# A change to a kernel

A Trainium2 kernel in raw Bass. Each change is traced through the code before it is run; then its result is given, and at the end why.

## The inputs

From the reference program:

~~~python
kernel_name = 'mk_dlrm_tower_d1_rec_r8_039e06'
~~~

The reference program's inputs, by name, type and shape:

~~~text
dense_ctx: float32 [512, 16]
ids: int32 [512, 32]
tbl_0: float32 [125000, 64]
tbl_1: float32 [1000, 64]
tbl_2: float32 [1250, 64]
tbl_3: float32 [125000, 64]
tbl_4: float32 [12500, 64]
tbl_5: float32 [1000, 64]
tbl_6: float32 [1000, 64]
tbl_7: float32 [1250, 64]
tbl_8: float32 [12500, 64]
tbl_9: float32 [1250, 64]
tbl_10: float32 [1250, 64]
tbl_11: float32 [125000, 64]
tbl_12: float32 [1250, 64]
tbl_13: float32 [1250, 64]
tbl_14: float32 [1000, 64]
tbl_15: float32 [1250, 64]
tbl_16: float32 [12500, 64]
tbl_17: float32 [1000, 64]
tbl_18: float32 [1000, 64]
tbl_19: float32 [1250, 64]
tbl_20: float32 [1000, 64]
tbl_21: float32 [12500, 64]
tbl_22: float32 [1250, 64]
tbl_23: float32 [12500, 64]
tbl_24: float32 [12500, 64]
tbl_25: float32 [1250, 64]
tbl_26: float32 [1250, 64]
tbl_27: float32 [1000, 64]
tbl_28: float32 [12500, 64]
tbl_29: float32 [1250, 64]
tbl_30: float32 [1250, 64]
tbl_31: float32 [1000, 64]
W_top1: float32 [272, 512]
b_top1: float32 [512]
W_top2: float32 [512, 256]
b_top2: float32 [256]
W_top3: float32 [256, 1]
L0_rec_W0: float32 [128, 1024]
L0_rec_b0: float32 [128]
L0_rec_W1: float32 [128, 4096]
L0_rec_b1: float32 [128]
~~~

## The kernel

This version passes the check below.

~~~python
from contextlib import ExitStack
import numpy as np
import concourse.bass as bass
from concourse import mybir
B, F, DE, H = 512, 32, 64, 128
P = 128
NC = B // P
HF = F // 2
NS = HF // 2
NX = HF * HF
NBK = 2 * NS
BW = HF + 4
NP = NBK * BW
NQ = 4
CW = NP // NQ
TB = HF + 1
NT = NBK // NQ * TB
NN = NT + 1
BP = P // 2
KB = 4
NK = BP // KB
NJ = NK // 2
KP = 2 * KB
XW = HF + NS
PPS = 2
F1, F2 = 512, 256
DC = 16
NG = 4
NDT = (NN + 3) // 4
VORDER = [*[("cross", m) for m in range(HF, F)], *[("near", m) for m in range(HF)],
          *[("near", m) for m in range(HF, F)], *[("cross", m) for m in range(HF)]]
V_BY_DVE = (24, 26, 28, 30, 48, 50, 52, 54)
X_BEHIND_V = {25: 0, 48: 1, 63: 2}
DORDER = (*range(9, 17), *range(9), 17)
D_BY_DVE = (9, 11, 13, 15, 17)
WARM = 10
XPAIR = {1: 0, 3: 1, 5: 2}
TILES = {1: (5, 4, 4, 4, 4, 4), 2: (5, 5, 5, 5, 5, 5), 3: (5, 5, 5, 5, 5, 5)}
AHEAD, BEHIND = (40, 35, 35), 12
XFIELDS = F // NG
LAYER = {6: "h1", 7: "h2"}
def bank_uses():
    uses = [(("x", 0, g), 4 + g % 2) for g in range(NG)]
    later = []
    for c in range(NC):
        for j in range(NJ):
            if c and j in LAYER:
                later.append((LAYER[j], c - 1, 0))
            if c < NC - 1 and j in XPAIR:
                later.append(("x", c + 1, XPAIR[j]))
        if c:
            later.append(("y", c - 1, 0))
        if c < NC - 1:
            later.append(("x", c + 1, NG - 1))
    return uses + [(use, 4 + i % 2) for i, use in enumerate(later)]
def build(nc, ids, tables, near_a, near_b, cross_a, cross_b, w1t, w0z, b0, b1, ctxt, wt1, bt1, wt2, bt2, wt3, out):
    f32, i32 = mybir.dt.float32, mybir.dt.int32
    ALU, ACT = mybir.AluOpType, mybir.ActivationFunctionType
    with ExitStack() as ctx:
        def sb(name, shape, dt=f32):
            return ctx.enter_context(nc.sbuf_tensor(name, shape, dt))
        def sem(name):
            return ctx.enter_context(nc.semaphore(name))
        xt_n, u_n = BP * 2 * XW, CW * P
        U_AT = 2 * xt_n
        D_AT = U_AT + u_n
        MAIN_N = U_AT + 2 * u_n
        main = sb("main", [P, MAIN_N])
        XT = main[:, 0:U_AT].rearrange("p (c b m) -> p c b m", c=2, m=2 * XW)
        U = main[:, U_AT:MAIN_N].rearrange("p (c n h b) -> p c n h b", c=2, h=2, b=BP)
        W1T = main[:, U_AT:U_AT + F * H].rearrange("p (m o) -> p m o", m=F)
        near_at = U_AT + F * H
        NEAR, NEAR_B = [main[:, near_at + i * NQ * NN:near_at + (i + 1) * NQ * NN].rearrange("p (q n) -> p q n", q=NQ)
                        for i in range(2)]
        cross_at = near_at + 2 * NQ * NN
        CROSS, CROSS_B = [main[:, cross_at + i * NX:cross_at + (i + 1) * NX] for i in range(2)]
        assert cross_at + 2 * NX <= D_AT and NN <= CW
        D = main[:, D_AT:D_AT + NN * P].rearrange("p (n q m) -> p n q m", q=NQ, m=F)
        coef = sb("coef", [P, NN * H])
        DT = coef[:, :].rearrange("p (n o) -> p n o", o=H)
        FX = coef[:, 0:F * NX].rearrange("p (m n) -> p m n", m=F)
        def in_main(at, dims):
            return bass.AP(main[:, 0:1].tensor, at, [[MAIN_N, P]] + dims)
        def in_fx(at, dims):
            return bass.AP(coef[:, 0:1].tensor, at, [[NN * H, P]] + dims)
        PP = sb("PP", [P, PPS, KP, NP])
        W0Z = sb("W0Z", [P, 8, H])
        ZT = sb("ZT", [P, 2, P])
        XG = sb("XG", [P, F, DE])
        WT1, WT1C, WT2 = sb("WT1", [P, 2, F1]), sb("WT1C", [P, F1]), sb("WT2", [P, 4, F2])
        H1, H2, Y = sb("H1", [P, 4, P]), sb("H2", [P, 2, P]), sb("Y", [1, B])
        CTX = sb("CTX", [P, B])
        ident = sb("ident", [P, P])
        idx = sb("idx", [P, NC, F], i32)
        b0s, b1s = sb("b0s", [P, 1]), sb("b1s", [P, 1])
        b64 = sb("b64", [P, 2])
        bt1s, bt2s, wt3s = sb("bt1s", [P, 4]), sb("bt2s", [P, 2]), sb("wt3s", [P, 2])
        psum = ctx.enter_context(nc.psum_tensor("psum", [P, 8, 512], f32))
        bank = [psum[:, i, :] for i in range(8)]
        XP = bank[7][:, 0:KP * F].rearrange("p (b m) -> p b m", m=F)
        def in_xp(at, dims):
            return bass.AP(psum[:, 0, 0:1].tensor, 7 * 512 + at, [[8 * 512, P]] + dims)
        ids_in, cross_in, near_in, small_in = sem("ids_in"), sem("cross_in"), sem("near_in"), sem("small_in")
        w1_in = [sem(f"w1_in{i}") for i in range(8)]
        w0z_in, mlp_in = sem("w0z_in"), sem("mlp_in")
        id_zero, id_done = sem("id_zero"), sem("id_done")
        gathered = [sem(f"gathered{i}") for i in range(NG)]
        zeroed, padded = sem("zeroed"), sem("padded")
        cross_sum, near_sum, b_sum = sem("cross_sum"), sem("near_sum"), sem("b_sum")
        v_mm, v_act, v_dve = sem("v_mm"), sem("v_act"), sem("v_dve")
        moved = sem("moved")
        dt_mm, dt_act, dt_dve = sem("dt_mm"), sem("dt_act"), sem("dt_dve")
        pair_act = sem("pair_act")
        x_mm, x_act, x_dve = sem("x_mm"), sem("x_act"), sem("x_dve")
        xt_full = sem("xt_full")
        pp_ready, e_ready, xp_ready = sem("pp_ready"), sem("e_ready"), sem("xp_ready")
        t_mm, u_ev = sem("t_mm"), sem("u_ev")
        z_mm, z_ev = sem("z_mm"), sem("z_ev")
        h1_mm, h1_ev, h2_mm, h2_ev = sem("h1_mm"), sem("h1_ev"), sem("h2_mm"), sem("h2_ev")
        y_mm, y_ev, out_done = sem("y_mm"), sem("y_ev"), sem("out_done")
        pair_uses = bank_uses()
        pair_bank, pair_out, pair_before, last_use, layers_out = {}, {}, {}, {}, 0
        for use, to in pair_uses:
            pair_bank[use] = to
            if use[0] == "x":
                _, c, g = use
                pair_out[use] = [(x_act, NG * c + g + 1)]
                if c or g == NG - 1:
                    pair_out[use].append((x_dve, NG * (c - 1) + g + 2))
            else:
                layers_out += 1
                pair_out[use] = [(pair_act, layers_out)]
            if to in last_use:
                pair_before[use] = last_use[to]
            last_use[to] = use
        def x_out(engine, copy, c, g, p):
            engine.wait_ge(x_mm, NG * c + g + 1)
            src = bank[pair_bank["x", c, g]][BP * p:BP * p + BP, :].rearrange("d (i b) -> d b i", i=4)
            at = NS + XFIELDS * g + p
            for h in range(2):
                rows = slice(BP * h, BP * h + BP)
                last = copy(XT[rows, c % 2, :, at:at + XFIELDS - 1:2], src[:, rows, :])
            return last
        def wait_v(engine, n):
            dve_has = len([i for i in V_BY_DVE if i < n])
            engine.wait_ge(v_act, n - dve_has)
            if dve_has:
                engine.wait_ge(v_dve, dve_has)
        def wait_out(engine, use):
            for done, count in pair_out[use]:
                engine.wait_ge(done, count)
        def v_out(copy, n):
            what, m = VORDER[n]
            src = bank[n % 4]
            if what == "near":
                return copy(D[:, :, :, m].rearrange("p n q -> p q n"),
                            src[:, 0:NQ * NN].rearrange("p (q n) -> p q n", q=NQ))
            if m < HF:
                return copy(FX[:, m, :], src[:, 0:NX])
            return copy(FX[:, m, :].rearrange("p (j a) -> p a j", a=HF), src[:, 0:NX].rearrange("p (a j) -> p a j", a=HF))
        def coefficient_slot(n):
            return coef[:, 4 * n * H:min(4 * n + 4, NN) * H]
        block = ctx.enter_context(nc.Block())
        @block.sync
        def _(sp):
            sp.dma_start(idx[:, :, :], ids).then_inc(ids_in, 16)
            sp.dma_start(CROSS, cross_a).then_inc(cross_in, 16)
            sp.dma_start(CROSS_B, cross_b).then_inc(cross_in, 16)
            for i in (4, 5, 6, 7, 0, 1, 2, 3):
                sp.dma_start(W1T[:, 4 * i:4 * i + 4, :], w1t[:, 4 * i:4 * i + 4, :]).then_inc(w1_in[i], 16)
            sp.dma_start(W0Z[:, :, :], w0z).then_inc(w0z_in, 16)
            sp.dma_start(WT1[:, :, :], wt1[0:2 * P, :].rearrange("(k p) n -> p k n", p=P)).then_inc(mlp_in, 16)
            sp.wait_ge(padded, 2)
            sp.dma_start(WT1C[0:DC, :], wt1[2 * P:, :]).then_inc(mlp_in, 16)
            sp.dma_start(WT2[:, :, :], wt2.rearrange("(k p) n -> p k n", p=P)).then_inc(mlp_in, 16)
            sp.wait_ge(y_ev, 1)
            sp.dma_start(out.rearrange("b o -> o b"), Y[:, :]).then_inc(out_done, 16)
            sp.wait_ge(out_done, 16)
        @block.gpsimd
        def _(pool):
            pool.memset(ident[:, :], 0.0).then_inc(id_zero, 1)
            pool.wait_ge(id_zero, 1)
            pool.affine_select(out=ident[:, :], in_=ident[:, :], compare_op=ALU.not_equal, fill=1.0, base=0,
                               pattern=[[-1, P]], channel_multiplier=1).then_inc(id_done, 1)
            pool.wait_ge(ids_in, 16)
            for c in range(NC):
                for f in range(F):
                    g = f // XFIELDS
                    if c and f % XFIELDS == 0:
                        pool.wait_ge(gathered[g], 16 * XFIELDS * c)
                        pool.wait_ge(x_mm, NG * (c - 1) + g + 1)
                    pool.indirect_dma_start(
                        out=XG[:, f, :], out_offset=None, in_=tables[f],
                        in_offset=bass.IndirectOffsetOnAxis(ap=idx[:, c, f:f + 1], axis=0),
                    ).then_inc(gathered[g], 16)
        @block.vector
        def _(dve):
            v = nc.vector
            v.memset(CTX[:, :], 0.0).then_inc(padded, 1)
            v.memset(WT1C[:, :], 0.0).then_inc(padded, 1)
            dve.wait_ge(cross_in, 32)
            v.tensor_tensor(CROSS, CROSS, CROSS_B, ALU.add).then_inc(cross_sum, 1)
            ends = PP[:, :, :, :].rearrange("p s b (n w) -> p (s b) n w", w=BW)
            v.memset(ends[:, :, 0:1, BW - 1], 1.0).then_inc(zeroed, 1)
            v.memset(ends[:, :, 1:NBK, BW - 1], 0.0).then_inc(zeroed, 1)
            v.memset(NEAR[:, 1:NQ, NT:NN], 0.0).then_inc(zeroed, 1)
            dve.wait_ge(near_in, 48)
            other, other_b = [t[:, 0, 0:NT].rearrange("p (g n) -> p g n", g=2)[:, :, HF:] for t in (NEAR, NEAR_B)]
            v.tensor_tensor(other, other, other_b, ALU.add).then_inc(near_sum, 1)
            v.tensor_tensor(NEAR[:, 1:, 0:NT], NEAR[:, 1:, 0:NT], NEAR_B[:, 1:, 0:NT], ALU.add).then_inc(near_sum, 1)
            dve.wait_ge(small_in, 96)
            v.tensor_scalar_mul(b64[:, 0:1], b0s[:, :], float(DE)).then_inc(b_sum, 1)
            v.tensor_scalar_mul(b64[:, 1:2], b1s[:, :], float(DE)).then_inc(b_sum, 1)
            def move(half, second, f0, f1):
                m0, base = (0, HF * NX) if half else (HF, 0)
                turn = 1 if half else -1
                for s in range(1 if second else 0, NS):
                    start = f0 - turn * s if second else f0
                    wrap = (-turn * s) % HF
                    cuts = {start % HF, (start + f1 - f0 - 1) % HF + 1, wrap, 0, HF}
                    cuts = sorted(cuts)
                    for j0, j1 in zip(cuts, cuts[1:]):
                        field = (j0 + turn * s) % HF if second else j0
                        if not f0 <= field < f1:
                            continue
                        q, n = s // 2, (2 * half + s % 2) * TB + j0
                        d = in_main(D_AT + n * P + q * F + m0, [[P, j1 - j0], [1, HF]])
                        other = (j0 + turn * s) % HF
                        off = base + (other * NX + j0 * HF if second else j0 * NX + other * HF)
                        last = v.tensor_tensor(d, d, in_fx(off, [[NX + HF, j1 - j0], [1, HF]]), ALU.add)
                if f0 <= (NS if second else 0) < f1:
                    d = in_main(D_AT + (2 * half * TB + HF) * P + m0, [[F, NQ], [TB * P, 2], [1, HF]])
                    off = base + (NS * NX if second else NS * HF)
                    last = v.tensor_tensor(d, d, in_fx(off, [[2 * (NX + HF), NQ], [NX + HF, 2], [1, HF]]), ALU.add)
                last.then_inc(moved, 1)
            def coefficients_out(i):
                dve.wait_ge(dt_mm, i + 1)
                slot = coefficient_slot(DORDER[i])
                v.tensor_copy(slot, bank[i % 4][:, 0:slot.shape[1]]).then_inc(dt_dve, 1)
            def v_copies(n0, n1):
                for n in V_BY_DVE:
                    if n0 <= n < n1:
                        dve.wait_ge(v_mm, n + 1)
                        v_out(v.tensor_copy, n).then_inc(v_dve, 1)
            v_copies(0, F)
            wait_v(dve, F)
            move(1, False, 0, HF)
            dve.wait_ge(moved, 1)
            move(1, True, 0, HF)
            v_copies(F, 2 * F)
            wait_v(dve, 2 * F - NS)
            move(0, False, 0, NS)
            dve.wait_ge(moved, 3)
            move(0, True, 0, NS)
            wait_v(dve, 2 * F)
            dve.wait_ge(moved, 4)
            move(0, False, NS, HF)
            dve.wait_ge(moved, 5)
            move(0, True, NS, HF)
            for i in D_BY_DVE:
                coefficients_out(i)
            def repeat(c, b0, b1):
                if b0 == 0:
                    wait_out(dve, ("x", c, NG - 1))
                at = (c % 2) * xt_n + b0 * 2 * XW
                v.tensor_copy(in_main(at, [[2 * XW, b1 - b0], [NS + F, 2], [1, NS]]),
                              in_main(at + HF, [[2 * XW, b1 - b0], [NS, 2], [1, NS]])).then_inc(xt_full, 1)
                dve.wait_ge(xt_full, 2 * c + (1 if b0 == 0 else 2))
            def products(c, j):
                n = NJ * c + j
                if n >= PPS:
                    dve.wait_ge(t_mm, 2 * (n - PPS + 1))
                dve.wait_ge(xp_ready, n + 1)
                pp = PP[:, n % PPS].rearrange("p b (s w) -> p b s w", w=BW)
                parts = 1 if j else 2
                nb = KP // parts
                for i in range(parts):
                    lo = nb * i
                    x0 = (c % 2) * xt_n + (KP * j + lo) * 2 * XW + NS
                    for g in range(2):
                        at = x0 + g * HF
                        v.tensor_tensor(pp[:, lo:lo + nb, g * NS:(g + 1) * NS, 0:HF],
                                        in_xp(lo * F + g * HF, [[F, nb], [0, NS], [1, HF]]),
                                        in_main(at, [[2 * XW, nb], [2 * g - 1, NS], [1, HF]]), ALU.mult)
                    x = XT[:, c % 2, KP * j + lo:KP * j + lo + nb, NS:NS + F].rearrange("p b (g m) -> p b g m", g=2)
                    v.tensor_tensor(pp[:, lo:lo + nb, :, HF].rearrange("p b (g m) -> p b g m", g=2),
                                    XP[:, lo:lo + nb, :].rearrange("p b (g m) -> p b g m", g=2)[:, :, :, 0:NS],
                                    x[:, :, :, NS:HF], ALU.mult).then_inc(pp_ready, 2 // parts)
            for c in range(NC):
                x_out(dve, v.tensor_copy, c, NG - 1, 1).then_inc(x_dve, 1)
                repeat(c, 0, KP)
                for j in range(NJ):
                    products(c, j)
                    if j == 0:
                        repeat(c, KP, BP)
                    if c < NC - 1 and j - 2 in XPAIR:
                        x_out(dve, v.tensor_copy, c + 1, XPAIR[j - 2], 1).then_inc(x_dve, 1)
            for k in (1, 3):
                dve.wait_ge(h1_mm, 4 * (NC - 1) + k + 1)
                v.tensor_scalar(H1[:, k, :], bank[k][:, 0:P], bt1s[:, k:k + 1], 0.0, ALU.add, ALU.max).then_inc(h1_ev, 1)
            dve.wait_ge(h2_mm, 2 * NC)
            v.tensor_scalar(H2[:, 1, :], bank[5][:, 0:P], bt2s[:, 1:2], 0.0, ALU.add, ALU.max).then_inc(h2_ev, 1)
        @block.scalar
        def _(act):
            a = nc.scalar
            def copy(dst, src):
                return a.activation(dst, src, ACT.Copy)
            for dst, src in ((NEAR[:, :, 0:NT], near_a), (NEAR_B[:, :, 0:NT], near_b), (NEAR[:, 0, NT:NN], b0)):
                act.dma_start(dst, src).then_inc(near_in, 16)
            for dst, src in ((b0s[:, :], b0), (b1s[:, :], b1), (bt1s[:, :], bt1), (bt2s[:, :], bt2), (wt3s[:, :], wt3)):
                act.dma_start(dst, src).then_inc(small_in, 16)
            act.wait_ge(padded, 2)
            act.dma_start(CTX[0:DC, :], ctxt).then_inc(small_in, 16)
            for n in range(2 * F):
                if n not in V_BY_DVE:
                    act.wait_ge(v_mm, n + 1)
                    v_out(copy, n).then_inc(v_act, 1)
                if n in X_BEHIND_V:
                    x_out(act, copy, 0, X_BEHIND_V[n], 0)
                    x_out(act, copy, 0, X_BEHIND_V[n], 1).then_inc(x_act, 1)
            for i, n in enumerate(DORDER):
                if i not in D_BY_DVE:
                    act.wait_ge(dt_mm, i + 1)
                    slot = coefficient_slot(n)
                    copy(slot, bank[i % 4][:, 0:slot.shape[1]]).then_inc(dt_act, 1)
            def x_copy(n):
                c, j = divmod(n, NJ)
                wait_out(act, ("x", c, NG - 1))
                act.wait_ge(x_mm, NG * (c + 1))
                if n:
                    act.wait_ge(pp_ready, 2 * n)
                copy(XP, XT[:, c % 2, KP * j:KP * j + KP, NS:NS + F]).then_inc(xp_ready, 1)
            def e_columns(n):
                c, j = divmod(n, NJ)
                wait_out(act, ("x", c, NG - 1))
                if n >= PPS:
                    act.wait_ge(t_mm, 2 * (n - PPS + 1))
                copy(PP[:, n % PPS].rearrange("p b (s w) -> p b s w", w=BW)[:, :, :, HF + 1:HF + 3],
                     XT[:, c % 2, KP * j:KP * j + KP, NS:NS + F].rearrange("p b (s w) -> p b s w", w=2)).then_inc(e_ready, 1)
            x_out(act, copy, 0, NG - 1, 0).then_inc(x_act, 1)
            x_copy(0)
            e_columns(0)
            e_columns(1)
            x_copy(1)
            act.wait_ge(b_sum, 2)
            def moments_out(c, k):
                n = NK * c + k
                act.wait_ge(t_mm, n + 1)
                if c == 1 and k == 0:
                    act.wait_ge(dt_mm, NDT)
                if c >= 2 and k == 0:
                    act.wait_ge(z_mm, c - 1)
                copy(U[:, c % 2, :, :, KB * k:KB * k + KB].rearrange("p n h i -> p h n i"),
                     psum[:, 2 * (n % 2):2 * (n % 2) + 2, 0:KB * CW].rearrange("p h (i n) -> p h n i", i=KB)).then_inc(u_ev, 1)
            def z_out(c):
                act.wait_ge(z_mm, c + 1)
                a.activation(ZT[:, 1, :], bank[6][:, 0:P], ACT.Identity, bias=b64[:, 1:2]).then_inc(z_ev, 1)
                a.activation(ZT[:, 0, :], bank[6][:, P:2 * P], ACT.Identity, bias=b64[:, 0:1]).then_inc(z_ev, 1)
            def layer_out(c, layer):
                src = bank[pair_bank[layer, c, 0]]
                if layer == "h1":
                    act.wait_ge(h1_mm, 4 * (c + 1))
                    for k in range(4):
                        last = a.activation(H1[:, k, :], src[:, k * P:k * P + P], ACT.Relu, bias=bt1s[:, k:k + 1])
                elif layer == "h2":
                    act.wait_ge(h2_mm, 2 * (c + 1))
                    for n in range(2):
                        last = a.activation(H2[:, n, :], src[:, n * P:n * P + P], ACT.Relu, bias=bt2s[:, n:n + 1])
                else:
                    act.wait_ge(y_mm, c + 1)
                    last = copy(Y[:, P * c:P * c + P], src[0:1, 0:P])
                last.then_inc(pair_act, 1)
            for c in range(NC):
                for j in range(NJ):
                    moments_out(c, 2 * j)
                    moments_out(c, 2 * j + 1)
                    if j < NJ - 2:
                        x_copy(NJ * c + j + 2)
                        e_columns(NJ * c + j + 2)
                    if c and j in LAYER:
                        layer_out(c - 1, LAYER[j])
                    if c and j == 5:
                        z_out(c - 1)
                    if c < NC - 1 and j in XPAIR:
                        x_out(act, copy, c + 1, XPAIR[j], 0).then_inc(x_act, 1)
                if c:
                    layer_out(c - 1, "y")
                if c < NC - 1:
                    x_out(act, copy, c + 1, NG - 1, 0).then_inc(x_act, 1)
                    x_copy(NJ * (c + 1))
                    e_columns(NJ * (c + 1))
                    e_columns(NJ * (c + 1) + 1)
                    x_copy(NJ * (c + 1) + 1)
            z_out(NC - 1)
            for k in (0, 2):
                act.wait_ge(h1_mm, 4 * (NC - 1) + k + 1)
                a.activation(H1[:, k, :], bank[k][:, 0:P], ACT.Relu, bias=bt1s[:, k:k + 1]).then_inc(h1_ev, 1)
            act.wait_ge(h2_mm, 2 * (NC - 1) + 1)
            a.activation(H2[:, 0, :], bank[4][:, 0:P], ACT.Relu, bias=bt2s[:, 0:1]).then_inc(h2_ev, 1)
            act.wait_ge(y_mm, NC)
            copy(Y[:, B - P:B], bank[6][0:1, 0:P]).then_inc(y_ev, 1)
        @block.tensor
        def _(pe):
            mm, transpose = nc.tensor.matmul, nc.tensor.transpose
            pe.wait_ge(id_done, 1)
            for _ in range(WARM):
                mm(bank[7][:, 0:P], ident[:, :], ident[:, :], start=True, stop=True)
            def x_group(c, g):
                pe.wait_ge(gathered[g], 16 * XFIELDS * (c + 1))
                if (use := ("x", c, g)) in pair_before:
                    wait_out(pe, pair_before[use])
                for i in range(4):
                    f = XFIELDS * g + 2 * i
                    last = transpose(bank[pair_bank[use]][:, i * P:(i + 1) * P],
                                     XG[:, f:f + 2, :].rearrange("p f d -> p (f d)"), ident[:, :])
                last.then_inc(x_mm, 1)
            for n, (what, m) in enumerate(VORDER):
                if n == 0:
                    pe.wait_ge(cross_sum, 1)
                if n == HF:
                    pe.wait_ge(near_sum, 2)
                    pe.wait_ge(zeroed, 3)
                if n < F and m % 4 == 0:
                    pe.wait_ge(w1_in[m // 4], 16)
                if n >= 4:
                    wait_v(pe, n - 3)
                pairs = CROSS if what == "cross" else NEAR.rearrange("p q n -> p (q n)")
                mm(bank[n % 4][:, 0:pairs.shape[1]], W1T[:, m, :], pairs, start=True, stop=True).then_inc(v_mm, 1)
                if n in X_BEHIND_V:
                    x_group(0, X_BEHIND_V[n])
            def wait_coefficients(i):
                dve_has = len([k for k in D_BY_DVE if k < i])
                pe.wait_ge(dt_act, i - dve_has)
                if dve_has:
                    pe.wait_ge(dt_dve, dve_has)
            for i, n in enumerate(DORDER):
                if i == 0:
                    wait_v(pe, 2 * F)
                    pe.wait_ge(moved, 2)
                if n == 0:
                    pe.wait_ge(moved, 6)
                if i >= 4:
                    wait_coefficients(i - 3)
                for k in range(min(4, NN - 4 * n)):
                    last = transpose(bank[i % 4][:, k * P:(k + 1) * P], D[:, 4 * n + k].rearrange("p q m -> p (q m)"), ident[:, :])
                last.then_inc(dt_mm, 1)
            x_group(0, NG - 1)
            def moments(c, k):
                n = NK * c + k
                pe.wait_ge(pp_ready, n + 1)
                if k % 2 == 0:
                    pe.wait_ge(e_ready, n // 2 + 1)
                if n == 0:
                    wait_coefficients(NDT)
                if n >= 2:
                    pe.wait_ge(u_ev, n - 1)
                for i in range(KB):
                    for q in range(NQ):
                        for h in range(2):
                            lo = BP * h
                            pp = PP[lo:lo + BP, n // 2 % PPS, k % 2 * KB + i, :].rearrange("p (g w) -> p g w", g=2)
                            last = mm(bank[2 * (n % 2) + h][F * q:F * q + F, i * CW:i * CW + CW],
                                      XT[lo:lo + BP, c % 2, KB * k + i, NS:NS + F],
                                      pp[:, :, q * 2 * BW:(q + 1) * 2 * BW], start=True, stop=True)
                last.then_inc(t_mm, 1)
            def contract(c):
                if c:
                    pe.wait_ge(z_ev, 2 * c)
                z1, z0 = bank[6][:, 0:P], bank[6][:, P:2 * P]
                pe.wait_ge(u_ev, NK * (c + 1))
                if c == 0:
                    pe.wait_ge(w0z_in, 16)
                for n in range(8):
                    mm(z0, W0Z[:, n, :], U[:, c % 2, n // 2 * BW + TB + n % 2].rearrange("p h b -> p (h b)"),
                       start=n == 0, stop=n == 7)
                    yield
                for n in range(NN):
                    at = n // TB * BW + n % TB if n < NT else BW - 1
                    last = mm(z1, DT[:, n, :], U[:, c % 2, at].rearrange("p h b -> p (h b)"), start=n == 0, stop=n == NN - 1)
                    if n == NN - 1:
                        last.then_inc(z_mm, 1)
                    yield
            def context(c, k, to):
                mm(to, WT1C[:, k * P:k * P + P], CTX[:, P * c:P * c + P], start=True, stop=False)
            def layer_1(k, to):
                cols = slice(k * P, (k + 1) * P)
                mm(to, WT1[:, 0, cols], ZT[:, 0, :], start=False, stop=False)
                mm(to, WT1[:, 1, cols], ZT[:, 1, :], start=False, stop=True).then_inc(h1_mm, 1)
            def layer_2(n, to):
                for k in range(4):
                    last = mm(to, WT2[:, k, n * P:(n + 1) * P], H1[:, k, :], start=k == 0, stop=k == 3)
                last.then_inc(h2_mm, 1)
            def layer_3(to):
                for k in range(2):
                    last = mm(to, wt3s[:, k:k + 1], H2[:, k, :], start=k == 0, stop=k == 1)
                last.then_inc(y_mm, 1)
            def layers(c, layer):
                to = bank[pair_bank[layer, c, 0]]
                wait_out(pe, pair_before[layer, c, 0])
                if layer == "h1":
                    pe.wait_ge(z_ev, 2 * (c + 1))
                    pe.wait_ge(mlp_in, 48)
                    for k in range(4):
                        context(c, k, to[:, k * P:k * P + P])
                        layer_1(k, to[:, k * P:k * P + P])
                elif layer == "h2":
                    wait_out(pe, ("h1", c, 0))
                    for n in range(2):
                        layer_2(n, to[:, n * P:n * P + P])
                else:
                    wait_out(pe, ("h2", c, 0))
                    layer_3(to[0:1, 0:P])
            tiles = iter(())
            for c in range(NC):
                for j in range(NJ):
                    moments(c, 2 * j)
                    moments(c, 2 * j + 1)
                    for _ in range(TILES[c][j] if c and j < len(TILES[c]) else 0):
                        next(tiles)
                    if c and j in LAYER:
                        layers(c - 1, LAYER[j])
                    if c < NC - 1 and j in XPAIR:
                        x_group(c + 1, XPAIR[j])
                tiles = contract(c)
                if c < NC - 1:
                    for _ in range(AHEAD[c]):
                        next(tiles)
                if c:
                    layers(c - 1, "y")
                if c < NC - 1:
                    x_group(c + 1, NG - 1)
                    for _ in range(BEHIND):
                        next(tiles)
            for _ in tiles:
                pass
            pe.wait_ge(u_ev, NK * NC)
            for k in range(4):
                context(NC - 1, k, bank[k][:, 0:P])
            pe.wait_ge(z_ev, 2 * NC)
            for k in range(4):
                layer_1(k, bank[k][:, 0:P])
            pe.wait_ge(h1_ev, 4)
            for n in range(2):
                layer_2(n, bank[4 + n][:, 0:P])
            pe.wait_ge(h2_ev, 2)
            layer_3(bank[6][0:1, 0:P])
def kernel(**inputs):
    import concourse.bacc as bacc
    from concourse.bass_utils import run_bass_kernel_spmd
    a = {n: np.asarray(x) for n, x in inputs.items()}
    w0 = a["L0_rec_W0"].reshape(H, F, F)
    i, j = [], []
    for q in range(NQ):
        for block in range(4):
            g, s = block // 2, 2 * q + block % 2
            for n, shift in [(n, s) for n in range(HF)] + [(s, NS)]:
                i.append(HF * g + n)
                j.append(HF * g + (n + (shift if g else -shift)) % HF)
    arrays = {
        "ids": a["ids"].reshape(NC, P, F).transpose(1, 0, 2),
        **{f"tbl_{f}": a[f"tbl_{f}"] for f in range(F)},
        "near_a": w0[:, i, j].reshape(H, NQ, NT), "near_b": w0[:, j, i].reshape(H, NQ, NT),
        "cross_a": w0[:, :HF, HF:].reshape(H, NX), "cross_b": w0[:, HF:, :HF].transpose(0, 2, 1).reshape(H, NX),
        "w1t": a["L0_rec_W1"].reshape(H, F, H).transpose(2, 1, 0),
        "w0z": w0.reshape(H, F, 2, 4, 4).transpose(3, 1, 2, 4, 0).reshape(P, 8, H),
        "b0": a["L0_rec_b0"].reshape(H, 1), "b1": a["L0_rec_b1"].reshape(H, 1),
        "ctxt": a["dense_ctx"].T, "wt1": a["W_top1"], "bt1": a["b_top1"].reshape(4, P).T,
        "wt2": a["W_top2"], "bt2": a["b_top2"].reshape(2, P).T, "wt3": a["W_top3"].reshape(2, P).T,
    }
    arrays = {n: np.ascontiguousarray(x) for n, x in arrays.items()}
    nc = bacc.Bacc("TRN2", target_bir_lowering=False, num_devices=1)
    d = {n: nc.dram_tensor(f"in_{n}", x.shape, mybir.dt.from_np(x.dtype), kind="ExternalInput").ap()
         for n, x in arrays.items()}
    out = nc.dram_tensor("out", (B, 1), mybir.dt.float32, kind="ExternalOutput").ap()
    build(nc, d["ids"], [d[f"tbl_{f}"] for f in range(F)], d["near_a"], d["near_b"], d["cross_a"], d["cross_b"],
          d["w1t"], d["w0z"], d["b0"], d["b1"], d["ctxt"], d["wt1"], d["bt1"], d["wt2"], d["bt2"], d["wt3"], out)
    r = run_bass_kernel_spmd(nc, [{f"in_{n}": x for n, x in arrays.items()}], core_ids=[0])
    return r.results[0]["out"]
~~~

## The check

Each version is built for the chip and then run in the instruction-level simulator with its race detector on. The run must end, and the outputs must be finite and agree with the reference within bounds. A version can fail by a data race, a semaphore race, a deadlock, NaN or inf, wrong values, a read of memory that it has not written, or a refusal by the build. The simulator fills memory that was never written with NaN and refuses most reads of bytes that still belong to an earlier tile.

## Change 1, to the kernel above

~~~diff
--- before.py
+++ after.py
@@ -36,7 +36,7 @@
 WARM = 10
 XPAIR = {1: 0, 3: 1, 5: 2}
 TILES = {1: (5, 4, 4, 4, 4, 4), 2: (5, 5, 5, 5, 5, 5), 3: (5, 5, 5, 5, 5, 5)}
-AHEAD, BEHIND = (40, 35, 35), 12
+AHEAD, BEHIND = (28, 24, 24), 12
 XFIELDS = F // NG
 LAYER = {6: "h1", 7: "h2"}
 def bank_uses():
~~~

### Trace

1. The diff has one hunk: `AHEAD, BEHIND = (40, 35, 35), 12` becomes `(28, 24, 24), 12`. It sets how many `next(tiles)` calls the tensor queue makes after `tiles = contract(c)` for c = 0, 1, 2. The calls issue matmuls into bank 6 (z0 and z1), reading W0Z, DT and U. The semaphores involved are `z_mm`, incremented inside the generator, and through it `z_ev`. No shape, bank or allocation changes.

2. Size of the generator. HF = 16, NS = 8, NBK = 16, NQ = 4, TB = 17, so NT = 16/4*17 = 68 and NN = 69. NJ = NK/2 = 16/2 = 8. `contract(c)` yields once per matmul: 8 in the z0 loop and 69 in the z1 loop, 77 in all. The only increment is `if n == NN - 1: last.then_inc(z_mm, 1)`, so it is reached on the 77th `next`.

3. Who drains it? For c = 0 there are AHEAD[0] calls, then BEHIND, then `TILES[1][j]` for j = 0..5 in the next chunk. Before: 40 + 12 + (5+4+4+4+4+4 = 25) = 77. After: 28 + 12 + 25 = 65. For contract(1): before 35 + 12 + 30 = 77, after 24 + 12 + 30 = 66. For contract(2): 66 likewise. Contract(3) takes TILES nowhere and is drained by `for _ in tiles: pass`.

4. Could something else drain the leftover 12 matmuls of contract(0)? `TILES[c][j] if c and j < len(TILES[c]) else 0` gives 0 for j = 6 and 7, since the tuple has six entries. After j = 7 of c = 1, `tiles = contract(c)` rebinds the name and the old generator is dropped. The closing `for _ in tiles` sees only contract(3). So z1 steps n = 57..68 of contract(0) are never issued: 65 steps are 8 of z0 and n = 0..56 of z1. No StopIteration arises either, as fewer calls are made than steps exist.

5. Consequence on `z_mm`. In the first trip of c = 1, the scalar queue reaches j = 5 and runs `z_out(c - 1)`, that is `act.wait_ge(z_mm, 1)`. No increment of z_mm exists in the tensor stream for contract(0). The earliest one in program order would be contract(3)'s final step, as contracts 1 and 2 are also cut at 66. The scalar engine stops there.

6. Can the tensor queue get past to contract(3) anyway? At c = 1, j = 6 it does moments(1, 12) and moments(1, 13), n = 28 and 29, waiting `u_ev` >= 27 and 28. The scalar queue has done moments_out through k = 11, so u_ev = 28: both pass. Their `pp_ready` (29, 30) comes from the vector engine's products(1, 6), behind x_copy(14), and `e_ready` 15 from e_columns(14); both copies are issued at j = 4. Next `layers(0, "h1")` runs.

7. Its first wait is `wait_out(pe, pair_before["h1", 0, 0])`. In `later`, h1 has index 7, bank 5; the prior user is x(2, 1), index 5, copied out at scalar j = 3 and by the vector engine at j = 5, so that closes. Then `pe.wait_ge(z_ev, 2 * (c + 1))` with c = 0 asks for 2. `z_ev` is incremented only in `z_out`, which is blocked on z_mm >= 1. The tensor engine waits for the scalar engine, and the scalar engine waits for a matmul that is not in the stream. The vector engine soon stops too, at products for want of `t_mm` or `xp_ready`.

8. Is anything faulty met earlier? With fewer matmuls ahead, `x_group(1, 3)` issues sooner, but it still waits `gathered[3]` and `wait_out(pe, pair_before[use])` before writing its bank. Contract(0) still begins with `pe.wait_ge(u_ev, NK * (c + 1))` = 16, covering all its U reads. U half 1, which overlays D, is written only after `act.wait_ge(dt_mm, NDT)`. DT is complete through `wait_coefficients(NDT)` at moments n = 0. Bank 6 is written by matmuls only and read nowhere before the stop, so its unfinished sum cannot be seen. No race or unwritten read is added on this path.

9. Weighing: a stall is certain on every schedule, since it depends on the count 65 against 77 and not on timing. Wrong values from a truncated z sum would need z_ev to advance, which it cannot. The forecast is a deadlock in chunk c = 1, with the scalar engine at `z_mm` >= 1 and the tensor engine at `z_ev` >= 2.

Verdict before the run: it deadlocks (chance of passing: 2 in 100).

### Result

The version deadlocked.

~~~text
DeadlockException: Deadlock detected!
simulate(): machine quiescent with 19 timeline(s) still parked — deadlock:
  core 0 I-1243: parked on SemWait { wait: SyncWait { sync_type: semaphore, id: 142, ant_name: Some("z_mm"), wait_mode: sem_ge_imm, wait_value: Some(1), wait_reg: None }, receive_overhead_ns: 8 }
  core 0 I-2979: parked on SemWait { wait: SyncWait { sync_type: semaphore, id: 143, ant_name: Some("z_ev"), wait_mode: sem_ge_imm, wait_value: Some(2), wait_reg: None }, receive_overhead_ns: 12 }
  core 0 I-464: parked on SemWait { wait: SyncWait { sync_type: semaphore, id: 133, ant_name: Some("x_mm"), wait_mode: sem_ge_imm, wait_value: Some(12), wait_reg: None }, receive_overhead_ns: 8 }
[cut]
~~~

## Trying a fix

Steps 3 to 7 found it: 65 of 77 calls leave `z_mm` below 1 in `z_out(0)` and `z_ev` below 2 in `layers(0, "h1")`. `x_mm` 12 needs the later `x_group(2, 3)`. Shortfalls are 12, 11 and 11, so `TILES` must absorb them; one `BEHIND` value cannot.

~~~diff
--- before.py
+++ after.py
@@ -36,5 +36,5 @@
 WARM = 10
 XPAIR = {1: 0, 3: 1, 5: 2}
-TILES = {1: (5, 4, 4, 4, 4, 4), 2: (5, 5, 5, 5, 5, 5), 3: (5, 5, 5, 5, 5, 5)}
+TILES = {1: (7, 6, 6, 6, 6, 6), 2: (7, 7, 7, 7, 7, 6), 3: (7, 7, 7, 7, 7, 6)}
 AHEAD, BEHIND = (28, 24, 24), 12
 XFIELDS = F // NG
~~~

The sums become 28 + 12 + 37, 24 + 12 + 41 and 24 + 12 + 41, each exactly 77, so no step is lost and `next` never meets an exhausted generator. The last step still comes at j = 5, before `layers` at j = 6. `U` is still guarded by `z_mm`, and bank 6 by `z_ev`. The moved matmuls only shift timing, so a hidden race is the small remaining risk. Chance of passing: 96 in 100.

The patched version passed the check.

The run confirms that the new `TILES` line closes the deadlock, and no hidden fault showed in the simulator; the patched version was not run on a chip. The patch cures the fault and keeps the whole change, giving up only the lighter per-phase load of chunks 1 to 3. "`TILES` must absorb them" is too strong: `BEHIND` as a tuple of 24, 23 and 23, indexed by `c`, also totals 77.

## Why change 1 failed

The generators of contracts 0 to 2 must each be stepped exactly 77 times. The last step must come before the tensor queue reaches that contract's `layers(c - 1, "h1")` in the next chunk, since the only `z_mm` increment stands on the last matmul and that call waits for the `z_ev` that follows it. A 78th `next` would raise StopIteration while the kernel is built. The rule comes from the code. Before the change, sums of exactly 77 protected contracts 0 to 2. A chip would hang too (not run): contract(0)'s increment is absent from the program, and the Trainium skill's page on debugging hangs lists unsatisfiable semaphore waits as a cause.

The trace in hindsight. The forecast was right. Steps 3 to 5 decided it, and step 7 named the tensor engine's wait.

One side claim in step 7 does not hold: "The vector engine soon stops too, at products for want of `t_mm` or `xp_ready`". The last products call of chunk 1 needs `t_mm` >= 28 and `xp_ready` >= 16. The tensor engine has issued 30 moments groups, and `x_copy(15)` precedes `z_out` at j = 5. The vector engine therefore finishes chunk 1 and parks at `x_mm` >= 12 in `x_out`. The gpsimd queue reaches a wait for the same count at c = 3, g = 3, so the semaphore and count of the printed `x_mm` line fit either; both are bystanders.

Step 8's checks concern code before the stop. With the new `AHEAD`, the code beyond it ran only in the patched version, which passed.

To carry over. When a change alters how many steps of a hand-interleaved generator are issued per phase, add up every phase for each instance and compare with its yields, above all where its only semaphore increment is on the last step and the generator is then replaced undrained. Check also that the step with the increment is issued before its own queue waits for anything that depends on it.
